# A change to a kernel

A Trainium2 kernel in Tile. Each change is traced through the code before it is run; then its result is given, and at the end why.

## The reference

~~~python
import numpy as np
import jax
import jax.numpy as jnp
def _softmax(x, axis=-1):
    return jax.nn.softmax(x, axis=axis)
def _gelu(x):
    return jax.nn.gelu(x, approximate=True)
def _silu(x):
    return jax.nn.silu(x)
def _sigmoid(x):
    return jax.nn.sigmoid(x)
def _layernorm(x, axis=-1, eps=1e-05):
    m = jnp.mean(x, axis=axis, keepdims=True)
    v = jnp.var(x, axis=axis, keepdims=True)
    return (x - m) / jnp.sqrt(v + eps)
def _scatter_add(tgt, idx, src, axis=0):
    return tgt.at[idx].add(src)
def _segment_sum(src, seg, n):
    return jax.ops.segment_sum(src, seg, n)
kernel_name = 'mk_gnn_preln_d2_gnn_r8_844b83'
def setup_inputs(seed: int=0):
    np.random.seed(seed)
    _w = jnp.asarray
    def _rec_inputs():
        import jax
        import jax.numpy as jnp
        _gk = jax.random.key(seed)
        x = -0.0002117 + 1 * jax.random.normal(jax.random.fold_in(_gk, 1), (6250, 512), jnp.float32)
        src = jax.random.randint(jax.random.fold_in(_gk, 2), (100000,), 0, 6250, jnp.int32)
        dst = jnp.minimum((6250 * jax.random.uniform(jax.random.fold_in(_gk, 3), (100000,)) ** 2.0).astype(jnp.int32), 49999)
        _o = jnp.argsort(dst, stable=True)
        src = src[_o]
        dst = dst[_o]
        edge_attr_8 = jax.random.uniform(jax.random.fold_in(_gk, 13), (100000, 8), jnp.float32, 0.0, 1)
        return (x, src, dst, edge_attr_8)
    x, src, dst, edge_attr_8 = _rec_inputs()
    def _L0_gnn_setup():
        import jax, jax.numpy as jnp
        import numpy as np
        N = 6250
        E = 100000
        IN_DIM = 512
        OUT_DIM = 64
        NUM_HEADS = 8
        NEG_SLOPE = 0.2
        key = jax.random.key(seed)
        ks = jax.random.split(key, 8)
        feat = jax.random.normal(ks[0], (N, IN_DIM), dtype=jnp.float32)
        dist = jax.random.uniform(ks[1], (E, NUM_HEADS), dtype=jnp.float32)
        src = jax.random.randint(ks[2], (E,), 0, N, dtype=jnp.int32)
        dst = jax.random.randint(ks[3], (E,), 0, N, dtype=jnp.int32)
        W = jax.random.normal(ks[4], (NUM_HEADS * OUT_DIM, IN_DIM), dtype=jnp.float32) / np.sqrt(IN_DIM)
        b = jax.random.normal(ks[5], (NUM_HEADS * OUT_DIM,), dtype=jnp.float32) * 0.01
        w_att_src = jax.random.normal(ks[6], (NUM_HEADS, OUT_DIM), dtype=jnp.float32)
        w_att_dst = jax.random.normal(ks[7], (NUM_HEADS, OUT_DIM), dtype=jnp.float32)
        return {'feat': feat, 'dist': dist, 'src': src, 'dst': dst, 'W': W, 'b': b, 'w_att_src': w_att_src, 'w_att_dst': w_att_dst}
    _L0_gnn_all = _L0_gnn_setup()
    _L0_gnn_in = {k: v for k, v in _L0_gnn_all.items() if k in ('W', 'b', 'w_att_src', 'w_att_dst')}
    del _L0_gnn_all
    def _L1_gnn_setup():
        import jax, jax.numpy as jnp
        import numpy as np
        N_NODES = 1250
        N_EDGES = 20000
        IN_DIM = 512
        OUT_DIM = 512
        LN_EPS = 1e-05
        key = jax.random.key(seed)
        k_x, k_src, k_ws, k_wn = jax.random.split(key, 4)
        x = jax.random.normal(k_x, (N_NODES, IN_DIM), dtype=jnp.float32)
        edge_src = jax.random.randint(k_src, (N_EDGES,), 0, N_NODES, dtype=jnp.int32)
        edge_dst = jnp.repeat(jnp.arange(N_NODES, dtype=jnp.int32), N_EDGES // N_NODES)
        deg = jnp.full((N_NODES,), float(N_EDGES // N_NODES), dtype=jnp.float32)
        scale = 1.0 / np.sqrt(IN_DIM)
        W_self = jax.random.normal(k_ws, (OUT_DIM, IN_DIM), dtype=jnp.float32) * scale
        W_neigh = jax.random.normal(k_wn, (OUT_DIM, IN_DIM), dtype=jnp.float32) * scale
        bias = jnp.zeros((OUT_DIM,), dtype=jnp.float32)
        gamma = jnp.ones((OUT_DIM,), dtype=jnp.float32)
        beta = jnp.zeros((OUT_DIM,), dtype=jnp.float32)
        return {'x': x, 'edge_src': edge_src, 'edge_dst': edge_dst, 'deg': deg, 'W_self': W_self, 'W_neigh': W_neigh, 'bias': bias, 'gamma': gamma, 'beta': beta}
    _L1_gnn_all = _L1_gnn_setup()
    _L1_gnn_in = {k: v for k, v in _L1_gnn_all.items() if k in ('W_self', 'W_neigh', 'bias', 'gamma', 'beta')}
    del _L1_gnn_all
    return {'x': x, 'src': src, 'dst': dst, 'edge_attr_8': edge_attr_8, 'L0_gnn_W': _L0_gnn_in['W'], 'L0_gnn_b': _L0_gnn_in['b'], 'L0_gnn_w_att_src': _L0_gnn_in['w_att_src'], 'L0_gnn_w_att_dst': _L0_gnn_in['w_att_dst'], 'L1_gnn_W_self': _L1_gnn_in['W_self'], 'L1_gnn_W_neigh': _L1_gnn_in['W_neigh'], 'L1_gnn_bias': _L1_gnn_in['bias'], 'L1_gnn_gamma': _L1_gnn_in['gamma'], 'L1_gnn_beta': _L1_gnn_in['beta']}
def reference(x, src, dst, edge_attr_8, L0_gnn_W, L0_gnn_b, L0_gnn_w_att_src, L0_gnn_w_att_dst, L1_gnn_W_self, L1_gnn_W_neigh, L1_gnn_bias, L1_gnn_gamma, L1_gnn_beta):
    import jax
    import jax.numpy as jnp
    def _L0_gnn_ref(feat, dist, src, dst, W, b, w_att_src, w_att_dst):
        import jax, jax.numpy as jnp
        import numpy as np
        N = 6250
        E = 100000
        IN_DIM = 512
        OUT_DIM = 64
        NUM_HEADS = 8
        NEG_SLOPE = 0.2
        h = jax.nn.leaky_relu(feat @ W.T + b, negative_slope=NEG_SLOPE)
        h = h.reshape(N, NUM_HEADS, OUT_DIM)
        e_src = jnp.sum(h * w_att_src, axis=-1)
        e_dst = jnp.sum(h * w_att_dst, axis=-1)
        e = jax.nn.leaky_relu(e_src[src] + e_dst[dst], negative_slope=NEG_SLOPE)
        m = jax.ops.segment_max(e, dst, num_segments=N)
        ex = jnp.exp(e - m[dst])
        s = jax.ops.segment_sum(ex, dst, num_segments=N)
        a = ex / s[dst] * dist
        msg = h[src] * a[:, :, None]
        out = jax.ops.segment_sum(msg, dst, num_segments=N)
        return out.reshape(N, NUM_HEADS * OUT_DIM)
    def _L1_gnn_ref(x, edge_src, edge_dst, deg, W_self, W_neigh, bias, gamma, beta):
        import jax, jax.numpy as jnp
        import numpy as np
        N_NODES = 1250
        N_EDGES = 20000
        IN_DIM = 512
        OUT_DIM = 512
        LN_EPS = 1e-05
        n = x.shape[0]
        h_self = jnp.einsum('nd,od->no', x, W_self)
        neigh_sum = jax.ops.segment_sum(x[edge_src], edge_dst, num_segments=n)
        neigh_mean = neigh_sum / jnp.maximum(deg, 1.0)[:, None]
        h_neigh = jnp.einsum('nd,od->no', neigh_mean, W_neigh)
        h = h_self + h_neigh + bias
        mu = jnp.mean(h, axis=-1, keepdims=True)
        var = jnp.mean(jnp.square(h - mu), axis=-1, keepdims=True)
        h = (h - mu) * jax.lax.rsqrt(var + LN_EPS)
        return h * gamma + beta
    deg = jnp.maximum(jax.ops.segment_sum(jnp.ones(dst.shape, jnp.float32), dst, num_segments=6250), 1.0)
    h = jnp.maximum(_layernorm(x, axis=-1), 0.0)
    x = x + _L0_gnn_ref(h, edge_attr_8, src, dst, L0_gnn_W, L0_gnn_b, L0_gnn_w_att_src, L0_gnn_w_att_dst)
    h = jnp.maximum(_layernorm(x, axis=-1), 0.0)
    x = x + _L1_gnn_ref(h, src, dst, deg, L1_gnn_W_self, L1_gnn_W_neigh, L1_gnn_bias, L1_gnn_gamma, L1_gnn_beta)
    return x
_drawn_inputs = setup_inputs
def setup_inputs(seed=0):
    import zlib
    import numpy as np
    out = dict(_drawn_inputs(seed))
    spreads = {'L1_gnn_bias': (0.0, 0.1), 'L1_gnn_gamma': (1.0, 0.2), 'L1_gnn_beta': (0.0, 0.1)}
    factors = {'L0_gnn_b': 8.0}
    for name, (base, spread) in spreads.items():
        noise = np.random.default_rng([zlib.crc32(name.encode()), seed]).standard_normal(out[name].shape)
        drawn = base * np.exp(spread * noise) if base else spread * noise
        out[name] = jnp.asarray(drawn.astype(out[name].dtype))
    for name, factor in factors.items():
        out[name] = (out[name] * factor).astype(out[name].dtype)
    return out
~~~

## The kernel

This version passes the check below. Parts that the changes do not touch are left out, as marked.

~~~python
from contextlib import ExitStack
import concourse.bass as bass
import concourse.tile as tile
from concourse import mybir
from concourse.bass import ds
from concourse._compat import with_exitstack
FT = mybir.dt.float32
FR = mybir.dt.float32r
I32 = mybir.dt.int32
AF = mybir.ActivationFunctionType
OP = mybir.AluOpType
AX = mybir.AxisListType
N, D, E, H = 6250, 512, 100000, 8
NT = 49
NP = 57 * 128
SPARE = 49
NQ = 4
NL = 196
ES = NL * 128
T = 3
NW = 66
M = 64
LA = 2
NB = 4
KR = 9
PADE = E + 25440
PADROW = NP - 1
S0, SA_, SB = 9, 6, 7
SLOT = {S0 + SB * a + b: a * SA_ + b for a in range(10) for b in range(SA_) if S0 + SB * a + b < NW}
TS = 6
LATES = 7
# ... lines 32 to 37 stand in the diff
EPS = 1e-5
@with_exitstack
def gnn_kernel(ctx, tc, x, srcp, dstp, attrp, wt0, b0, wsrc, wdst, wts, wtn, bias1, gamma1, beta1, out):
    nc = tc.nc
    V, A, G, S, P = nc.vector, nc.scalar, nc.gpsimd, nc.sync, nc.tensor
    order = ExitStack()
    order.enter_context(tc.manual_schedule())
    def dram(name, shape, dt=FT):
# ... lines 46 to 54 stand in the diff
    ps = ctx.enter_context(tc.tile_pool(name="ps", bufs=1, space=bass.MemoryType.PSUM))
    def bank(tag, bufs=1):
        if tag == "m":
            m_[0] ^= 1
            tag, bufs = ("b", "f")[m_[0]], 1
        return ps.tile([128, 512], FT, name="ps_" + tag, tag=tag, bufs=bufs)
    w_ = [0]
# ... lines 62 to 67 left out
    wp = pro.enter_context(tc.tile_pool(name="wp", bufs=1))
    A.preload_act_table_set("natural_log_exp_and_others")
    jp = wp.tile([128, 128], I32, name="jp")
    G.iota(jp, pattern=[[1, 128]], base=0, channel_multiplier=-1)
# ... lines 72 to 74 left out
    G.iota(iota, pattern=[[1, 256]], base=0, channel_multiplier=0, allow_small_or_imprecise_dtypes=True)
# ... lines 76 to 87 left out
    for i in range(2):
        t_ = con.tile([128, H + 1], FT, name=f"rhsf{i}")
        V.tensor_copy(t_, diag)
        rhsf.append(t_)
    exs = []
    for i in range(2):
        t_ = con.tile([128, T, NQ, H + 1], FT, name=f"ex{i}")
        V.memset(t_, 1.0)
        exs.append(t_)
    edb = []
    for i in range(6):
        t_ = con.tile([128, NQ * H], FT, name=f"edb{i}")
        G.memset(t_, 0.0)
        edb.append(t_)
    slc = con.tile([128, NS + 1, 12], FT, name="slc")
    pcol = con.tile([128, 1], FT, name="pcol")
    V.tensor_scalar(pcol, jp[:, 0:1], -1.0, None, op0=OP.mult)
    def pad_rows():
# ... lines 106 to 117 stand in the diff
        b2 = tmp.tile([128, D], FT, name="tmp_b")[0:2]
        eng.dma_start(b2, bass.AP(tensor=src.tensor, offset=src.offset, ap=[[0, 2], [1, D]]))
        return b2
    def split_rows(keep, tmp, b2, name, eng=V):
        hi = tmp.tile([128, D], FR, name="tmp_hi")[0:2]
        eng.tensor_copy(hi, b2)
        lo = tmp.tile([128, D], FT, name="tmp_lo")[0:2]
        eng.tensor_tensor(out=lo, in0=b2, in1=hi.bitcast(FT), op=OP.subtract)
        eng.tensor_scalar(b2, hi.bitcast(FT), ident[0:2, 0:1], None, op0=OP.mult)
        rows = keep.tile([2, D], FR, name=name + "_rows")
        eng.tensor_scalar(lo, lo, ident[0:2, 1:2], None, op0=OP.mult)
        eng.tensor_tensor(out=rows, in0=lo, in1=b2, op=OP.add)
        return rows
    def load_weight(tmp, w, name, eng=A):
        raw = tmp.tile([128, 4, D], FT, name=name + "_raw", bufs=1)
# ... lines 133 to 135 left out
    def split_weight(keep, raw, name, engs=(V, V, V, V)):
        hi = keep.tile([128, 4, D], FR, name=name + "_whi")
        lo = keep.tile([128, 4, D], FR, name=name + "_wlo")
        for k in range(4):
            A.activation(hi[:, k], raw[:, k], AF.Copy)
            engs[k].tensor_tensor(out=lo[:, k], in0=raw[:, k], in1=hi[:, k].bitcast(FT), op=OP.subtract)
        return hi, lo
    def rstd_of(pool, var, width, name, dest=None, n=None):
# ... lines 144 to 147 left out
        A.activation(y, v, AF.Ln)
        A.activation(y, y, AF.Exp, scale=-0.5)
# ... lines 150 to 172 left out
    dpool = pro.enter_context(tc.tile_pool(name="dpool", bufs=2))
    tmp = pro.enter_context(tc.tile_pool(name="tmp", bufs=1))
    sizes = [1, 3, 3, 2] + [5] * 8
    first = [sum(sizes[:g]) for g in range(len(sizes))]
    where = [(g, i) for g, n in enumerate(sizes) for i in range(n)]
    xg, mvg, rsg, nbg = {}, {}, {}, {}
    SPLIT = 2
    def load_x(g):
        n, t0 = sizes[g], first[g]
        xg[g] = dpool.tile([128, 5, D], FT, name="xg", bufs=4)
        S.dma_start(xg[g][:, 0:n], x[t0 * 128:(t0 + n) * 128].rearrange("(t p) d -> p t d", p=128))
# ... lines 184 to 189 left out
    for i, w in enumerate((wsrc, wdst)):
        S.dma_start(watt[:, i], bass.AP(tensor=w.tensor, offset=w.offset, ap=[[0, 128], [1, D]]))
    load_x(3)
    ip = pro.enter_context(tc.tile_pool(name="ip", bufs=1))
    bqi = ip.tile([128, 3], I32, name="bqi")
    S.dma_start(bqi, bass.AP(tensor=dstp.tensor, offset=dstp.offset + 1 + E // 4, ap=[[0, 128], [E // 4, 3]]),
# ... lines 196 to 208 left out
    def i_convert():
        A.activation(dnf, dn, AF.Copy)
        yield
        A.activation(dpf, dp, AF.Copy)
# ... lines 213 to 240 left out
    def i_load():
        for q in range(NQ):
            sreg[q] = 0 if q == 0 else S.value_load(sint[0:1, q:q + 1], min_val=0, max_val=E)
            for t_, src, o in ((sn, srcp, 0), (dnn, dstp, 1), (dpp, dstp, 0)):
                S.dma_start(t_[:, q], src[ds(sreg[q] + o, ES)].rearrange("(f p e) -> p f e", p=98, e=128))
# ... lines 246 to 250 left out
    def attr_load(c):
        nt = min(CH * T, NL - c * CH * T)
        AN[c] = attrs[0:NQ * CH * T]
        for q in range(NQ):
            S.dma_start(attrs[q * nt:(q + 1) * nt, :],
                        attrp[ds(sreg[q] + c * CH * T * 128, nt * 128), :].rearrange("(t e) h -> t (e h)", e=128))
# ... lines 257 to 262 left out
    def i_float():
        for a_, b_ in ((dnnf, dnn), (snf, sn), (dppf, dpp)):
            for q in range(0, NQ, 2):
                A.activation(a_[:, q:q + 2], b_[:, q:q + 2], AF.Copy)
                yield
    dstt = ip.tile([128, NQ, NL], FT, name="dstt")
    def i_turn(srcs, dest, f):
# ... lines 270 to 273 left out
        A.activation(dest[:, :, f * 98:f * 98 + 98], pv, AF.Copy)
        yield
    def i_pen():
        pen = ip.tile([98, NQ, 2, 128], FT, name="pen_n")
        G.tensor_tensor(out=pen, in0=dnnf, in1=dppf, op=OP.subtract)
        yield
        yield
        G.tensor_scalar(pen, pen, 0.0, -BIG, op0=OP.is_gt, op1=OP.mult)
# ... lines 282 to 289 stand in the diff
    br = ip.tile([1, NQ, NW], FT, name="br")
    bmx = ip.tile([1, NQ], FT, name="bmx")
    bbs = ip.tile([128, NQ, NW], FT, name="bbs")
    dfb = ip.tile([128, NQ, NW], FT, name="dfb")
    def i_base():
        V.tensor_copy(dfr, dstt[0:1, :, 0:NL:T])
        V.tensor_scalar(bmx, bhi[0:1, :], -float(M), 0.0, op0=OP.add, op1=OP.max)
        V.tensor_tensor(out=br, in0=dfr, in1=bmx.unsqueeze(2).to_broadcast([1, NQ, NW]), op=OP.min)
# ... lines 298 to 305 left out
    def i_spread():
        for row, dest in ((br, bbs), (dfr, dfb)):
            p = bank("z")
            pv = p[:, 0:NQ * NW]
            P.matmul(pv, ones[0:1, :], row.rearrange("p q w -> p (q w)"), start=True, stop=True)
# ... lines 311 to 313 left out
    def i_rel():
        w = NW - 1
        for q in range(NQ):
            p_, q2 = divmod(q, 2)
            G.tensor_tensor(out=dsr[:, 0:w, p_, :, q2], in0=dstt[:, q, 0:w * T].rearrange("p (w j) -> p w j", j=T),
                            in1=bbs[:, q, 0:w].unsqueeze(2).to_broadcast([128, w, T]), op=OP.subtract)
            G.tensor_tensor(out=dsr[:, w, p_, 0:1, q2], in0=dstt[:, q, w * T:w * T + 1], in1=bbs[:, q, w:w + 1],
                            op=OP.subtract)
            yield
    def i_shift():
        for q in range(NQ):
            p_, q2 = divmod(q, 2)
            r = slice(64 * q2, 64 * q2 + 64)
# ... lines 327 to 332 left out
        for q in range(NQ):
            V.tensor_tensor(out=rf, in0=dfb[:, q, 1:KR], in1=bbs[:, q, 0:KR - 1], op=OP.subtract)
            V.tensor_scalar(rm, rf, float(M - 1), qm[:, q:q + 1], op0=OP.is_le, op1=OP.mult)
            V.scalar_tensor_tensor(rf, rf, float(M * q + 1), rm, op0=OP.add, op1=OP.mult)
# ... lines 337 to 342 left out
    def i_slot1():
        G.iota(sl_at, pattern=[[SB, 10], [1, SA_]], base=S0, channel_multiplier=0, allow_small_or_imprecise_dtypes=True)
        G.iota(spare, pattern=[[0, 16], [1, 8]], base=SPARE, channel_multiplier=0, allow_small_or_imprecise_dtypes=True)
# ... lines 346 to 380 left out
    def i_slot2():
        p = bank("s")
        P.transpose(p[0:R, 0:R], sl["key"].to_broadcast([R, R]), ident[0:R, 0:R])
# ... lines 384 to 400 left out
    def i_slot3():
        p = bank("s")
        P.transpose(p[0:R, 0:R], sl["u"].to_broadcast([R, R]), ident[0:R, 0:R])
# ... lines 404 to 426 left out
    def i_flag():
# ... lines 428 to 435 left out
        V.tensor_tensor(out=wn, in0=wn, in1=b1.unsqueeze(2).to_broadcast([1, NQ, NW]), op=OP.min)
# ... lines 437 to 439 left out
        V.tensor_scalar(f[:, 1:2], f[:, 1:2], float(M - 1), None, op0=OP.is_gt)
# ... lines 441 to 443 left out
        V.tensor_scalar(f[:, 2:3], f[:, 2:3], float(M), None, op0=OP.is_lt)
# ... lines 445 to 451 left out
        V.tensor_scalar(f[:, 3:4], f[:, 3:4], float(ES), None, op0=OP.is_gt)
        V.tensor_scalar(f[:, 4:5], sl["tm"][0:1, NT - 1:NT], float(NS), None, op0=OP.is_ge)
        yield
        e1 = dstt[0:1, :, KR * T + LA:(NW - 1) * T:T]
        V.tensor_tensor(out=wn[:, :, 0:n], in0=e1, in1=b1.unsqueeze(2).to_broadcast([1, NQ, n]), op=OP.is_le)
# ... lines 457 to 472 left out
        for f in range(2):
            yield from i_turn(snf, idx, f)
        for f in (i_pen, i_attr, i_rel, i_shift, i_slot1, i_slot2, i_slot3, i_flag):
            yield from f()
    def by_act(t):
        return sizes[where[t][0]] == 5 and where[t][1] >= SPLIT
    def stats(t):
# ... lines 480 to 485 stand in the diff
            junk = dpool.tile([128, D], FT, name="junk_a", bufs=1)
            A.activation(junk, xg[g][:, i], AF.Copy, scale=-1.0 / D, accum_out=av[:, i, 0:1])
            A.activation(junk, xg[g][:, i], AF.Square, bias=av[:, i, 0:1], accum_out=av[:, i, 1:2])
        else:
            s6 = dpool.tile([128, 6], FT, name="s6")
            V.bn_stats(s6, xg[g][:, i])
            V.bn_aggr(mv[:, i], s6)
        if i == n - 1:
            work.append(scales(g))
    def scales(g):
        mv, av, n = mvg[g][0], mvg.pop(g)[-1], sizes[g]
        if by_act(first[g] + n - 1):
# ... lines 498 to 508 left out
    def norm(t):
        g, i = where[t]
        st["hn", t] = hn = dpool.tile([128, D], FT, name="hn")
        A.activation(hn, xg[g][:, i], AF.Identity, scale=rsg[g][:, i:i + 1], bias=nbg[g][:, i:i + 1])
    def turn(t):
# ... lines 514 to 517 left out
        hi = dpool.tile([128, 4, 128], FR, name="hi", bufs=4)
        A.activation(hi.rearrange("p k n -> p (k n)"), pt, AF.Relu)
        lo = dpool.tile([128, 4, 128], FR, name="lo", bufs=4)
# ... lines 521 to 530 left out
    def mult(t):
        pm = st.pop(("pm", t))
        raw = dpool.tile([128, D], FT, name="raw")
        A.activation(raw, pm, AF.Copy)
        hr = dpool.tile([128, RW + H], FT, name="hr", bufs=5)
        V.scalar_tensor_tensor(hr[:, 0:D], raw, 0.2, raw, op0=OP.mult, op1=OP.max)
        pr = dpool.tile([128, 2, D], FT, name="pr", bufs=3)
        (G if t < NT - 2 else V).tensor_tensor(out=pr, in0=hr[:, None, 0:D].to_broadcast([128, 2, D]), in1=watt, op=OP.mult)
        st["pr", t] = (pr, hr)
    def heads(t):
# ... lines 541 to 543 left out
        S.dma_start(ed_d[t * 128:(t + 1) * 128, :], hr[:, RW:RW + H])
# ... lines 545 to 576 left out
    for t in range(NT):
# ... lines 578 to 593 left out
        for _ in range(3 if t == 0 else 2):
            if seen < min(NT, t + LEAD) and where[seen][0] in xg:
# ... lines 596 to 611 left out
    c_iota, c_kj, c_aa, c_rec = cb[:, 0:M], cb[:, M:M + 128], cb[:, 192:384], cb[:, 384:384 + H + 1]
    V.tensor_copy(c_iota, iota[:, 0:M])
    V.tensor_copy(c_kj, kj)
    kp = ctx.enter_context(tc.tile_pool(name="kp", bufs=1))
    keep = kp.tile([128, LATES + 1, D], FT, name="keep")
    lay0 = ExitStack()
    gp = lay0.enter_context(tc.tile_pool(name="gp", bufs=1))
    penb = [gp.tile([NQ * H, T * 128 + 1], FT, name=f"penb{i}") for i in range(4)]
    gbuf = gp.tile([128, NB, NQ, T, RW], FT, name="gbuf")
    lp = lay0.enter_context(tc.tile_pool(name="lp", bufs=2))
    GT, ES_, OHs, OHTs, PEN, AT, ZP, E_, PB, ET, MF, MR, NX, EX, AA, WS, WC, CS, FP, FD, RS, F9, SA, AP_ = ({} for _ in range(24))
# ... lines 623 to 625 left out
    def base(k, q):
        k -= k % GRP[q]
        if (k, q) not in breg:
            breg[k, q] = S.value_load(btab[0:1, q, k:k + 1], min_val=0, max_val=N - M)
        return breg[k, q]
    def gather(k):
# ... lines 632 to 635 left out
        for q, j in tiles:
            c = k * T + j
            G.indirect_dma_start(out=g_[:, q, j, :], out_offset=None, in_=h0_d,
                                 in_offset=bass.IndirectOffsetOnAxis(ap=idx[:, q, c:c + 1], axis=0))
# ... lines 640 to 653 left out
    def attr_copy(k, h):
        if h in AP_:
            pv = AP_.pop(h)
            A.activation(AT[k // CH + 1][:, h:h + 4, 0:pv.shape[2]], pv, AF.Copy)
    def ed_tile(k, p):
        return edb[k // GRP[1] % 3 if p == 0 else 3 + k % 3]
    def load_edges(k):
        n = njof(k) * 128
        for p in range(2):
            if p == 0 and k % GRP[1]:
# ... lines 664 to 672 stand in the diff
        if nj == T:
            V.tensor_tensor(out=oh.rearrange("p a j b n -> p (a j b) n"),
                            in0=c_iota[:, None, :].to_broadcast([128, 4 * T, M]),
                            in1=dsr[:, k].rearrange("p a j b -> p (a j b)").unsqueeze(2).to_broadcast([128, 4 * T, M]),
                            op=OP.is_equal)
        else:
            for p in range(2):
                V.tensor_tensor(out=oh[:, p, 0], in0=c_iota[:, None, :].to_broadcast([128, 2, M]),
                                in1=dsr[:, k, p, 0, :].unsqueeze(2).to_broadcast([128, 2, M]), op=OP.is_equal)
    def carry_sel(k, dt=FT):
        CS[k] = cs = lp.tile([128, 2, 128], dt, name="cs")
        V.tensor_tensor(out=cs, in0=c_kj[:, None, :].to_broadcast([128, 2, 128]),
                        in1=shp[:, :, k:k + 1].to_broadcast([128, 2, 128]), op=OP.is_equal)
# ... lines 686 to 691 left out
    def front_copy(k, p):
        n = njof(k) * 128
        A.activation(OHTs[k][:, p, 0:n], FP.pop((k, p))[:, 0:n], AF.Copy)
# ... lines 695 to 705 left out
    def soft_pick(k):
        nj = njof(k)
        ES_[k] = es = lp.tile([128, T, NQ * H], FT, name="es")
        A.activation(es[:, 0:nj].rearrange("p j (q h) -> p j q h", q=NQ),
                     GT[k][:, :, 0:nj, D:RW].rearrange("p q j h -> p j q h"), AF.Copy)
    def soft_copy(k):
        n = njof(k) * 128
        E_[k] = e = lp.tile([NQ * H, T * 128], FT, name="e")
        A.activation(e[:, 0:n], ZP[k][0:NQ * H, 0:n], AF.Copy)
# ... lines 715 to 719 left out
    def max_ahead(k):
        n = min(LA, njof(k)) * 128
        NX[k] = nx = lp.tile([NQ * H, LA * 128], FT, name="nx", bufs=1)
# ... lines 723 to 738 left out
    def soft_back(k):
        ET[k] = t_ = lp.tile([128, 2, T * NQ * H], FT, name="et")
        w = njof(k) * NQ * H
        A.activation(t_[:, :, 0:w], PB[k][:, 0:2 * T * NQ * H].rearrange("p (i w) -> p i w", i=2)[:, :, 0:w], AF.Copy)
# ... lines 743 to 751 left out
    def soft_exp(k):
# ... lines 753 to 755 left out
        A.activation(ex[:, 0:nj, :, 0:H], e[:, 0:nj], AF.Exp)
# ... lines 757 to 774 left out
    def fac_exp(k):
        A.activation(FD[k][:, 3:4], FD[k][:, 2:3], AF.Exp)
    def fac_rows(k):
        RS[k] = rs = lp.tile([NQ * H, 256], FT, name="rsel", bufs=1)
# ... lines 779 to 786 left out
                     skip_group_check=True)
    def fac_rest(k):
        F9[k] = f9 = lp.tile([128, 2, H + 2], FT, name="f9")
        V.tensor_scalar(f9[:, :, H + 1], FP[k][:, :, H], -1.0, 1.0, op0=OP.mult, op1=OP.add)
    def fac_all(k):
        f9 = F9[k]
        V.tensor_tensor(out=f9[:, :, 0:H + 1], in0=FP.pop(k), in1=f9[:, :, H + 1:H + 2].to_broadcast([128, 2, H + 1]),
# ... lines 794 to 800 stand in the diff
                        in1=f9[:, :, 0:H].unsqueeze(3).to_broadcast([128, 2, H, D // H]), op=OP.mult)
        V.tensor_tensor(out=wc[:, :, D:AW], in0=ws[:, :, D:AW], in1=f9[:, :, 0:H + 1], op=OP.mult)
    BK, SV, A2 = {}, {}, {}
    IDLE = (NW - 3, NW - 2)
    def message(k, p, i):
        if i < njof(k) - (njof(k) == T and not (p and k in IDLE)):
            eng = G if p and i and k in IDLE else V
            q = slice(2 * p, 2 * p + 2)
            x4 = GT[k][:, q, i, 0:D].rearrange("p b (h d) -> p b h d", h=H)
            eng.tensor_tensor(out=x4, in0=x4, in1=(AA if eng is V else A2)[k][:, i, q].unsqueeze(3).to_broadcast([128, 2, H, D // H]),
                              op=OP.mult)
    def message_part(k):
        if njof(k) == T:
            x3 = GT[k][:, 0, T - 1, 0:D // 2].rearrange("p (h d) -> p h d", d=D // H)
            V.tensor_tensor(out=x3, in0=x3, in1=AA[k][:, T - 1, 0, 0:H // 2].unsqueeze(2).to_broadcast([128, H // 2, D // H]),
                            op=OP.mult)
    def message_act(k, p, i):
# ... lines 818 to 820 left out
        elif njof(k) == T:
            q2, h0 = divmod(4 * i, H)
            for h in range(h0, h0 + 4):
                x_ = GT[k][:, 2 * p + q2, T - 1, h * 64:h * 64 + 64]
                A.activation(x_, x_, AF.Copy, scale=A2[k][:, T - 1, 2 * p + q2, h:h + 1])
    def add_up(k, p, j):
# ... lines 827 to 834 left out
        for q2 in range(2):
            r = slice(64 * q2, 64 * q2 + 64)
            P.matmul(w[r, :], oh[:, p, j, q2], g_[:, 2 * p + q2, j, 0:D], start=(j == 0), stop=False, skip_group_check=True)
        for q2 in range(2):
            r = slice(64 * q2, 64 * q2 + 64)
            P.matmul(sv[r, p], oh[:, p, j, q2], ex[:, j, 2 * p + q2], start=(j == 0 and p == 0), stop=False,
                     skip_group_check=True)
    def finish(k, p):
        w, sv = BK.pop(p), SV[k]
        if k:
            c = WC[k] if k < KR else WS[k - 1]
            P.matmul(w, CS[k][:, p], c[:, p, 0:D], start=False, stop=True, skip_group_check=True)
            P.matmul(sv[:, p], CS[k][:, p], c[:, p, D:AW], start=False, stop=True, skip_group_check=True)
# ... lines 848 to 850 left out
    def evac(k, p):
        w, sv = BK.pop((k, p)), SV[k]
        if p == 0:
            WS[k] = lp.tile([128, 2, AW], FT, name="ws")
        A.activation(WS[k][:, p, 0:D], w, AF.Copy)
        if p:
            A.activation(WS[k][:, :, D:AW], sv, AF.Copy)
            for d_ in (OHs, EX, AA, A2, SV, WC, CS):
# ... lines 859 to 861 left out
    def store(k, p, acc, width):
        for q2 in range(2):
            q = 2 * p + q2
            if k % GRP[q] == GRP[q] - 1 or k == NW - 1:
                i_ = S.dma_start(acc[ds(base(k, q), M), :], WS[k][64 * q2:64 * q2 + 64, p, 0:width])
                for qq in range(q):
                    if (k, qq) in acc_st:
                        tc.declare_no_dep(i_.ins, acc_st[k, qq].ins, reason="rows of another stream")
                acc_st[k, q] = i_
                S.nop()
            if k + 5 < NW:
                base(k + 5, q)
    late0, late1, DONE = [], [], []
    def apart(i_, s, others):
        if s in LATE:
            for o in others:
                tc.declare_no_dep(i_.ins, o.ins, reason="rows of another slot")
            others.append(i_)
            S.nop()
# ... lines 881 to 891 stand in the diff
        if engs[0] is V:
            rec = c_rec[:, 0:H]
            V.tensor_copy(rec, slc[:, s, 0:H])
        engs[0].tensor_tensor(out=sa3, in0=sa3, in1=rec.unsqueeze(2).to_broadcast([128, H, D // H]), op=OP.mult)
        yield
        engs[1].tensor_tensor(out=sx, in0=sx, in1=sa[:, 0:D], op=OP.add)
        yield
    def slot_run(s, engs=(V, V)):
        r, sa, sx = SA.pop(s)
        V.tensor_scalar(slc[:, s, 0:H + 1], sa[:, D:AW], 1.0, None, op0=OP.max)
        yield
        V.reciprocal(slc[:, s, 0:H + 1], slc[:, s, 0:H + 1])
        yield
        yield from residual(s, sa, sx, engs)
        s6 = lp.tile([128, 6], FT, name="s6_0")
        V.bn_stats(s6, sx)
        yield
        mv = lp.tile([128, 2], FT, name="mv_0")
        V.bn_aggr(mv, s6)
        yield
# ... lines 912 to 922 stand in the diff
        base(0, q)
    for k in range(NB - 1):
        gather(k)
    def when(k, f, *a):
        if 0 <= k < NW:
            f(k, *a)
    def later(f, end=NW):
        return lambda k, *a: f(k, *a) if 0 < k < end else None
    def evac1(k):
        evac(k, 1)
        for p in range(2):
            store(k, p, acc0_d, AW)
# ... lines 935 to 939 left out
    LATE = list(range(NS - LATES, NS))
    STEPS = dict(
        FT0=(3, front_turn, 0), FT0c=(3, front_copy, 0), FT1=(2, front_turn, 1), FT1c=(2, front_copy, 1),
        FD=(2, front_dst), EC=(2, soft_pick), SS=(2, soft_src), EZ=(2, soft_copy), SCF=(2, max_before), NX=(2, max_ahead),
# ... lines 944 to 958 left out
    def late_x(i):
        ROW[LATE[i]] = r = S.value_load(tab[0:1, LATE[i]:LATE[i] + 1], min_val=0, max_val=NP - 128)
        S.dma_start(keep[:, i], x[ds(r, 128), :])
    last = none()
    ROW = {}
    for k in range(-4, NW + 1):
        sl_ = slot_run(slot(k - 3)) if slot(k - 3) is not None and slot(k - 3) not in LATE else none()
        c, kk = divmod(k, CH)
        when(k + 4, load_edges)
        if slot(k - 2) is not None and slot(k - 2) not in LATE:
# ... lines 969 to 981 left out
        if NW - 6 < k <= NW - 2:
            for i in range(2 * (k - NW + 5), min(2 * (k - NW + 6), LATES)):
# ... lines 984 to 987 left out
    late_sa = gbuf[:, (NW - 4) % NB].rearrange("p q j r -> p (q j r)")[:, 0:LATES * AW].rearrange("p (i c) -> p i c", c=AW)
    for i, s_ in enumerate(LATE):
        S.dma_start(late_sa[:, i], acc0_d[ds(ROW[s_], 128), :])
    run(last)
    for r, hs in DONE:
        S.dma_start(h1_d[ds(r, 128), :], hs)
    DONE.clear()
    lmv = lp.tile([128, LATES, 2], FT, name="lmv", bufs=1)
    LHALF = (range(0, 4), range(4, LATES))
    def late_part(i):
        return slc[:, LATE[i[0]]:LATE[i[-1]] + 1]
    def late_ones(i):
        c = late_part(i)[:, :, 0:H + 1]
        V.tensor_scalar(c, late_sa[:, i[0]:i[-1] + 1, D:AW], 1.0, None, op0=OP.max)
        V.reciprocal(c, c)
    def late_mult(i):
        sa = late_sa[:, i]
        if i % 3 == 2:
            for h in range(H):
                c = slice(h * 64, h * 64 + 64)
                A.activation(sa[:, c], sa[:, c], AF.Copy, scale=slc[:, LATE[i], h:h + 1])
        else:
            step(residual(LATE[i], sa, keep[:, i], (G, G)))
    def late_add(i):
        (V if i in (0, 1, 3, 6) else G).tensor_tensor(out=keep[:, i], in0=keep[:, i], in1=late_sa[:, i, 0:D], op=OP.add)
    def late_stats(i):
        s6 = lp.tile([128, 6], FT, name="s6_0")
        V.bn_stats(s6, keep[:, i])
        V.bn_aggr(lmv[:, i], s6)
    def late_scales(i):
        c, mv = late_part(i), lmv[:, i[0]:i[-1] + 1]
        yield from rstd_of(lp, mv[:, :, 1], LATES, "lt", c[:, :, 9], n=len(i))
        V.scalar_tensor_tensor(c[:, :, 10], mv[:, :, 0], -1.0, c[:, :, 9], op0=OP.mult, op1=OP.mult)
    def late_relu(i):
        sa, c = late_sa[:, i], slc[:, LATE[i]]
        A.activation(sa[:, 0:D], keep[:, i], AF.Relu, scale=c[:, 9:10], bias=c[:, 10:11])
        apart(S.dma_start(h1_d[ds(ROW[LATE[i]], 128), :], sa[:, 0:D]), LATE[i], late0)
# ... lines 1025 to 1058 left out
    def gather1(k):
        for p in range(2):
            GT[k, p] = g_ = g1.tile([128, 2, T, D], FT, name="g")
            for q2 in range(2):
                for j in range(njof(k)):
                    c = k * T + j
                    G.indirect_dma_start(out=g_[:, q2, j, :], out_offset=None, in_=h1_d[0:NT * 128, :],
                                         in_offset=bass.IndirectOffsetOnAxis(ap=idx[:, 2 * p + q2, c:c + 1], axis=0))
    lay1 = ExitStack()
    wp1 = ctx.enter_context(tc.tile_pool(name="wp1", bufs=1))
    g1 = lay1.enter_context(tc.tile_pool(name="gp1", bufs=5))
    own1 = wp1.tile([128, LATES, D], FT, name="own1")
    small = lay1.enter_context(tc.tile_pool(name="small1", bufs=5))
    with tc.tile_pool(name="raw1", bufs=1) as tmp:
# ... lines 1073 to 1075 left out
        for i, v in enumerate((gamma1, beta1)):
            S.dma_start(gb[:, i], bass.AP(tensor=v.tensor, offset=v.offset, ap=[[0, 128], [1, D]]))
# ... lines 1078 to 1082 left out
    lp = lay1.enter_context(tc.tile_pool(name="lp1", bufs=2))
    WS.clear()
    HL = {}
    def add_up1(k, p, j):
# ... lines 1087 to 1090 left out
        for q2 in range(2):
            P.matmul(BK[p][64 * q2:64 * q2 + 64, :], OHs[k][:, p, j, q2], GT[k, p][:, q2, j, :], start=(j == 0),
                     stop=False, skip_group_check=True)
    def finish1(k, p):
# ... lines 1095 to 1100 left out
        A.activation(WS[k][:, p], w, AF.Copy)
# ... lines 1102 to 1105 left out
            WS.pop(k - 2, None)
    def carry_split(k, p):
        hi = lp.tile([128, D], FR, name=f"chi{p}", bufs=1)
        lo = lp.tile([128, D], FR, name=f"clo{p}", bufs=1)
        V.tensor_copy(hi, WS[k][:, p])
        V.tensor_tensor(out=lo, in0=WS[k][:, p], in1=hi.bitcast(FT), op=OP.subtract)
        HL[k, p] = (hi, lo)
# ... lines 1113 to 1127 stand in the diff
        n = s - LATE[0]
        return own1[:, n] if n >= 0 else keep[:, LATES] if n == -1 else attrs[:, (n + 3) * D:(n + 4) * D]
    def own_run(s):
        r, hs = SA.pop(s)
        hi, lo = parts_of(0)
        turned(hs, "t", hi, lo)
        yield
# ... lines 1135 to 1139 left out
        A.activation(own, pm, AF.Copy)
        yield
    def parts_of(i):
        return [lp.tile([128, 4, 128], FR, name=f"{n_}{i}", bufs=1) for n_ in ("hi", "lo")]
    def turned(src, tag, hi, lo):
        pt = bank(tag)
        for k in range(4):
            P.transpose(pt[:, k * 128:k * 128 + 128], src[:, k * 128:k * 128 + 128], ident)
        A.activation(hi.rearrange("p k n -> p (k n)"), pt, AF.Copy)
# ... lines 1149 to 1169 stand in the diff
            A.activation(sa, sa, AF.Copy, scale=slc[:, s, 8:9])
    def slot1_run(s):
        r, hs, sx, sa = SA.pop(s)
        parts = []
        for i, (src, tag) in enumerate(((hs, "t"), (sa, "z"))):
            if src is not None:
                parts.append(parts_of(i))
# ... lines 1177 to 1187 left out
        if s in OWN:
            o = lp.tile([128, D], FT, name="o1")
            V.scalar_tensor_tensor(o, pm, slc[:, s, 8:9], OWN[s], op0=OP.mult, op1=OP.add)
# ... lines 1191 to 1202 left out
        A.activation(o, pm, AF.Identity, scale=y, bias=nb)
        eng = G if LATE[0] - 2 <= s < LATE[0] else V
        eng.tensor_tensor(out=sx, in0=sx, in1=gb[:, 1], op=OP.add)
        yield
        eng.tensor_tensor(out=o, in0=o, in1=gb[:, 0], op=OP.mult)
        eng.tensor_tensor(out=o, in0=o, in1=sx, op=OP.add)
        DONE.append((r, o))
        yield
    def put_out():
        for r, o in DONE:
            S.dma_start(out[ds(r, 128), :], o)
        DONE.clear()
    NLATE = len(LATE)
# ... lines 1216 to 1222 left out
    def late_sums(i):
        s = LATE[i]
        r = S.value_load(tab[0:1, s:s + 1], min_val=0, max_val=NP - 128)
        y, sx = piece(), keep[:, i]
        S.dma_start(y, acc1_d[ds(r, 128), :])
        LT[i] = dict(s=s, r=r, y=y, sx=sx)
    def late_beta(i):
        G.tensor_tensor(out=LT[i]["sx"], in0=LT[i]["sx"], in1=gb[:, 1], op=OP.add)
    def late_turn(i):
# ... lines 1232 to 1236 left out
        A.activation(v["hi"].rearrange("p k n -> p (k n)"), pt, AF.Copy)
# ... lines 1238 to 1245 left out
    def late_stats(i):
# ... lines 1247 to 1249 left out
        V.scalar_tensor_tensor(v["y"], v["pm"], slc[:, v["s"], 8:9], OWN[v["s"]], op0=OP.mult, op1=OP.add)
# ... lines 1251 to 1273 left out
    def late_norm(i):
        v = LT[i]
        A.activation(v["y"], v["y"], AF.Identity, scale=v["rs"], bias=v["nb"])
    def late_end(i):
        v = LT.pop(i)
        (V if i == NLATE - 1 else G).tensor_tensor(out=v["y"], in0=v["y"], in1=gb[:, 0], op=OP.mult)
        (V if i > 2 else G).tensor_tensor(out=v["y"], in0=v["y"], in1=v["sx"], op=OP.add)
        apart(S.dma_start(out[ds(v["r"], 128), :], v["y"]), v["s"], late1)
# ... lines 1282 to 1285 left out
    for k in range(5):
        for q in range(NQ):
            base(k, q)
    def at(w, f):
        if slot(w) is not None:
            return f(slot(w))
        return none()
    free = [k for k in range(1, NW) if slot(k - 2) is None]
    own_at = dict(zip(free, [*LATE, *range(NS - LATES - 3, NS - LATES)]))
    def early(w, f):
        return at(w, f) if slot(w) not in LATE else none()
    last = none()
# ... lines 1298 to 1307 stand in the diff
        when(k, add_up1, 0, 1)
        step(last)
        step(sl_)
        when(k, add_up1, 0, 2)
        step(last)
        when(k, finish1, 0)
        when(k, store, 0, acc1_d, D)
# ... lines 1315 to 1329 left out
        when(k, store, 1, acc1_d, D)
        when(k, carry_split, 1)
        when(k + 1, carry_sel, FR)
        run(last)
        put_out()
        if k < NW - 2:
            step(sl_)
        early(k - 1, slot1_mean)
        run(pre)
        last = sl_
# ... lines 1340 to 1346 stand in the diff
            add_up1(k, p, j)
        finish1(k, p)
        store(k, p, acc1_d, D)
    for i in range(NLATE):
        late_sums(i)
    step(last)
    step(sl_)
# ... lines 1354 to 1374 left out
        while step(a) or step(b):
            step(b)
        late(late_end, i - 4)
    lay1.close()
    order.close()
    lp = ctx.enter_context(tc.tile_pool(name="lp2", bufs=2))
    fv = nc.values_load(flag[0:1, 0:1], min_val=0, max_val=1)
# ... lines 1382 to 1394 stand in the diff
                                 in_offset=bass.IndirectOffsetOnAxis(ap=ix, axis=0))
        def put(table, ix, src):
            G.indirect_dma_start(out=table, out_offset=bass.IndirectOffsetOnAxis(ap=ix, axis=0), in_=src, in_offset=None)
        def ends(r):
            ix = lp.tile([128, 2], I32, name="gix")
            S.dma_start(ix[:, 0:1], srcp[ds(r, 128)].rearrange("(p o) -> p o", o=1), allow_slow_non_contiguous=True)
            S.dma_start(ix[:, 1:2], dstp[ds(r + 1, 128)].rearrange("(p o) -> p o", o=1), allow_slow_non_contiguous=True)
            V.tensor_scalar(ix[:, 1:2], ix[:, 1:2], NT * 128 - 1, None, op0=OP.min)
            df = lp.tile([128, 1], FT, name="gdf")
            V.tensor_copy(df, ix[:, 1:2])
            pt = bank("t")
            P.transpose(pt[:, 0:128], df.to_broadcast([128, 128]), ident)
            eq = lp.tile([128, 128], FT, name="geq")
            V.tensor_scalar(eq, pt[:, 0:128], df, None, op0=OP.is_equal)
            return ix, eq
        def logit(ix):
            hg = lp.tile([128, RW], FT, name="ghg")
            fetch(hg, h0_d, ix[:, 0:1])
            e = lp.tile([128, H], FT, name="ge")
            fetch(e, ed_d, ix[:, 1:2])
            V.tensor_tensor(out=e, in0=e, in1=hg[:, D:RW], op=OP.add)
            V.scalar_tensor_tensor(e, e, 0.2, e, op0=OP.mult, op1=OP.max)
            return hg, e
        def add_rows(acc, ix, eq, src, width):
            cur = lp.tile([128, AW], FT, name="gcur")
            fetch(cur[:, 0:width], acc, ix[:, 1:2])
            w = bank("w", 2)
            P.matmul(w, eq, src[:, 0:D], start=True, stop=True)
            V.tensor_tensor(out=cur[:, 0:D], in0=cur[:, 0:D], in1=w, op=OP.add)
            if width > D:
                w2 = bank("s")
                P.matmul(w2[:, 0:width - D], eq, src[:, D:width], start=True, stop=True)
                V.tensor_tensor(out=cur[:, D:width], in0=cur[:, D:width], in1=w2[:, 0:width - D], op=OP.add)
            put(acc, ix[:, 1:2], cur[:, 0:width])
        with tc.For_i(0, NE * 128, 128) as r:
            ix, eq = ends(r)
            hg, e = logit(ix)
            pen = lp.tile([128, 128], FT, name="gpen")
            V.tensor_scalar(pen, eq, BIG, -BIG, op0=OP.mult, op1=OP.add)
            mh = lp.tile([128, H], FT, name="gmh")
            et = lp.tile([128, 128], FT, name="get")
            for h in range(H):
                pz = bank("z")
                P.transpose(pz[:, 0:128], e[:, h:h + 1].to_broadcast([128, 128]), ident)
                V.tensor_tensor(out=et, in0=pz[:, 0:128], in1=pen, op=OP.add)
                V.tensor_reduce(mh[:, h:h + 1], et, axis=AX.X, op=OP.max)
            mc = lp.tile([128, H], FT, name="gmc")
            fetch(mc, mx_d, ix[:, 1:2])
            V.tensor_tensor(out=mc, in0=mc, in1=mh, op=OP.max)
            put(mx_d, ix[:, 1:2], mc)
        with tc.For_i(0, NE * 128, 128) as r:
            ix, eq = ends(r)
            hg, e = logit(ix)
            mc = lp.tile([128, H], FT, name="gmc")
            fetch(mc, mx_d, ix[:, 1:2])
            V.tensor_tensor(out=e, in0=e, in1=mc, op=OP.subtract)
            ms_ = lp.tile([128, AW], FT, name="gms")
            A.activation(ms_[:, D:D + H], e, AF.Exp)
            V.memset(ms_[:, D + H:AW], 1.0)
            ga = lp.tile([128, H], FT, name="gat")
            S.dma_start(ga, attrp[ds(r, 128), :])
            V.tensor_tensor(out=ga, in0=ga, in1=ms_[:, D:D + H], op=OP.mult)
# ... lines 1457 to 1477 stand in the diff
_INS = ["x", "srcp", "dstp", "attrp", "wt0", "b0", "wsrc", "wdst", "wts", "wtn", "bias1", "gamma1", "beta1"]
def layout(x, src, dst, edge_attr_8, L0_gnn_W, L0_gnn_b, L0_gnn_w_att_src, L0_gnn_w_att_dst, L1_gnn_W_self,
           L1_gnn_W_neigh, L1_gnn_bias, L1_gnn_gamma, L1_gnn_beta):
    import numpy as np
    c = np.ascontiguousarray
    src, dst = np.asarray(src), np.asarray(dst)
    return dict(
        x=np.pad(np.asarray(x), ((0, NP - N), (0, 0))),
# ... lines 1486 to 1491 left out
def kernel(**inputs):
# ... lines 1493 to 1498 left out
    out = nc.dram_tensor("out", (NP, D), FT, kind="ExternalOutput").ap()
# ... lines 1500 to 1503 left out
~~~

## The check

Each version is built for the chip and then run in the instruction-level simulator with its race detector on. The run must end, and the outputs must be finite and agree with the reference within bounds. A version can fail by a data race, a semaphore race, a deadlock, NaN or inf, wrong values, a read of memory that it has not written, or a refusal by the build. The simulator fills memory that was never written with NaN and refuses most reads of bytes that still belong to an earlier tile. Tile gives a tile its slot at its first write; tiles of one tag take their slots in the order in which the code first writes them, while other ready work may be reordered; a deadlock over slots is found when the kernel is built.

## Change 1, to the kernel above

~~~diff
--- before.py
+++ after.py
@@ -32,6 +32,7 @@
 NS = len(SLOT) + TS
 RW = 520
 AW = 521
+XO, SO, RA = 528, 1040, 1552
 GRP = (4, 2, 1, 1)
 CH = 10
 BIG = 1.0e38
@@ -46,9 +47,9 @@
         return nc.dram_tensor(name, shape, dt, kind="Internal").ap()
     h0_d = dram("h0_d", [NT * 128, RW])
     ed_d = dram("ed_d", [NT * 128, H])
-    pen_d = dram("pen_d", [NQ * H, ES + 128])
-    acc0_d = dram("acc0_d", [NP, AW])
-    acc1_d = dram("acc1_d", [NP, D])
+    pen_d = dram("pen_d", [NQ, ES + 128])
+    acc_d = dram("acc_d", [NP, RA])
+    acc0_d, x_d, acc1_d = acc_d[:, 0:AW], acc_d[:, XO:XO + D], acc_d[:, SO:SO + D]
     h1_d = dram("h1_d", [NP, D])
     con = ctx.enter_context(tc.tile_pool(name="con", bufs=1))
     m_ = [0]
@@ -106,12 +107,12 @@
         zrow = wp.tile([128, D + 16], FT, name="zrow")
         G.memset(zrow, 0.0)
         a, n = divmod(NP - N, 128)
-        for acc, w in ((acc0_d, AW), (acc1_d, D)):
+        for acc, w in ((acc0_d, AW), (x_d, D), (acc1_d, D)):
             for i in range(a):
                 S.dma_start(acc[N + i * 128:N + i * 128 + 128, :], zrow[:, 0:w])
                 yield
             S.dma_start(acc[N + a * 128:NP, :], zrow[:n, 0:w])
-        S.dma_start(pen_d[:, ES:ES + 128], zrow[0:NQ * H, 0:128])
+        S.dma_start(pen_d[:, ES:ES + 128], zrow[0:NQ, 0:128])
     ones2 = con.tile([2, 128], FR, name="ones2")
     V.tensor_copy(ones2, ones[0:2, :])
     def load_rows(tmp, src, eng=A):
@@ -282,8 +283,7 @@
         yield
         for q in range(NQ):
             for f in range(2):
-                S.dma_start(pen_d[q * H:q * H + H, f * ES // 2:(f + 1) * ES // 2].rearrange("h (p e) -> p h e", e=128),
-                            pen[:, q, None, f].to_broadcast([98, H, 128]))
+                S.dma_start(pen_d[q, f * ES // 2:(f + 1) * ES // 2].rearrange("(p e) -> p e", e=128), pen[:, q, f])
             yield
         yield
     dfr = ip.tile([1, NQ, NW], FT, name="dfr")
@@ -480,6 +480,8 @@
         g, i = where[t]
         n = sizes[g]
         if i == 0:
+            r = slice(first[g] * 128, (first[g] + n) * 128)
+            S.dma_start(x_d[r].rearrange("(t p) d -> p t d", p=128), xg[g][:, 0:n])
             mvg[g] = [dpool.tile([128, 5, 2], FT, name=n_) for n_ in ("mv", "av")[0:1 + (n == 5)]]
         mv, av = mvg[g][0], mvg[g][-1]
         if by_act(t):
@@ -664,9 +666,12 @@
                 continue
             eb = ed_tile(k, p)
             for q2 in range(2):
-                S.dma_start(eb[64 * q2:64 * q2 + 64, (2 * p + q2) * H:(2 * p + q2 + 1) * H], ed_d[ds(base(k, 2 * p + q2), M), :])
+                for a, b in ((0, M - 3), (M - 3, M)):
+                    S.dma_start(eb[64 * q2 + a:64 * q2 + b, (2 * p + q2) * H:(2 * p + q2 + 1) * H],
+                                ed_d[ds(base(k, 2 * p + q2) + a, b - a), :])
         PEN[k] = pn = penb[k % 4]
-        S.dma_start(pn[:, 0:n + 1], pen_d[:, k * T * 128:k * T * 128 + n + 1])
+        row = pen_d[:, k * T * 128:k * T * 128 + n + 1]
+        S.dma_start(pn[:, 0:n + 1], bass.AP(tensor=row.tensor, offset=row.offset, ap=[row.ap[0], [0, H], row.ap[1]]))
     def onehot(k, bufs=5):
         nj = njof(k)
         OHs[k] = oh = lp.tile([128, 2, T, 2, M], FT, name="oh", bufs=bufs)
@@ -794,7 +799,7 @@
                         op=OP.add)
     def rescale(k):
         f9 = F9.pop(k)
-        WC[k] = wc = lp.tile([128, 2, AW], FT, name="wc", bufs=1)
+        WC[k] = wc = lp.tile([128, 2 * AW], FT, name="sa0", bufs=3).rearrange("p (a c) -> p a c", a=2)
         ws = WS[k - 1]
         V.tensor_tensor(out=wc[:, :, 0:D].rearrange("p a (h d) -> p a h d", h=H),
                         in0=ws[:, :, 0:D].rearrange("p a (h d) -> p a h d", h=H),
@@ -881,11 +886,9 @@
     def slot_load(s, r=None):
         if r is None:
             r = S.value_load(tab[0:1, s:s + 1], min_val=0, max_val=NP - 128)
-        sa = lp.tile([128, AW], FT, name="sa0")
-        S.dma_start(sa, acc0_d[ds(r, 128), :])
-        sx = lp.tile([128, D], FT, name="sx", bufs=3) if s + 1 != LATE[0] else keep[:, LATES]
-        S.dma_start(sx, x[ds(r, 128), :])
-        SA[s] = (r, sa, sx)
+        sa = lp.tile([128, 2 * AW], FT, name="sa0", bufs=3)[:, 0:SO]
+        S.dma_start(sa, acc_d[ds(r, 128), 0:SO])
+        SA[s] = (r, sa, sa[:, XO:SO])
     def residual(s, sa, sx, engs=(V, V)):
         sa3 = sa[:, 0:D].rearrange("p (h d) -> p h d", h=H)
         rec = slc[:, s, 0:H]
@@ -912,11 +915,12 @@
         y = yield from rstd_of(lp, mv[:, 1:2], 1, "s0", slc[:, s, 9:10])
         V.scalar_tensor_tensor(slc[:, s, 10:11], mv[:, 0:1], -1.0, y, op0=OP.mult, op1=OP.mult)
         yield
-        A.activation(sx, sx, AF.Relu, scale=y, bias=slc[:, s, 10:11])
+        hs = sx if s + 1 != LATE[0] else keep[:, LATES]
+        A.activation(hs, sx, AF.Relu, scale=y, bias=slc[:, s, 10:11])
         if s + 1 == LATE[0]:
-            DONE.append((r, sx))
+            DONE.append((r, hs))
         else:
-            S.dma_start(h1_d[ds(r, 128), :], sx)
+            S.dma_start(h1_d[ds(r, 128), :], hs)
     def none():
         return iter(())
     for q in range(NQ):
@@ -1113,15 +1117,13 @@
     def slot1_load(s, r=None):
         if r is None:
             r = S.value_load(tab[0:1, s:s + 1], min_val=0, max_val=NP - 128)
-        s0 = lp.tile([128, D], FT, name="s0_1")
-        S.dma_start(s0, acc0_d[ds(r, 128), 0:D])
-        sx = lp.tile([128, D], FT, name="sx1", bufs=4)
-        S.dma_start(sx, x[ds(r, 128), :])
-        SA[s] = (r, s0, sx)
+        sr = lp.tile([128, RA], FT, name="sr", bufs=3)
+        S.dma_start(sr, acc_d[ds(r, 128), :])
+        SA[s] = (r, sr[:, 0:D], sr[:, XO:XO + D], sr[:, SO:SO + D])
     OWN = {}
     def own_load(s):
         r = S.value_load(tab[0:1, s:s + 1], min_val=0, max_val=NP - 128)
-        hs = lp.tile([128, D], FT, name="hs")
+        hs = lp.tile([128, RA], FT, name="sr", bufs=3)[:, 0:D]
         S.dma_start(hs, h1_d[ds(r, 128), :])
         SA[s] = (r, hs)
     def own_place(s):
@@ -1149,21 +1151,16 @@
         V.tensor_tensor(out=lo.rearrange("p k n -> p (k n)"), in0=pt, in1=hi.rearrange("p k n -> p (k n)").bitcast(FT),
                         op=OP.subtract)
     def slot1_pre(s):
-        r, s0, sx = SA.pop(s)
+        r, s0, sx, sa = SA.pop(s)
         yield from residual(s, s0, sx)
         if s in OWN:
-            SA[s] = (r, None, sx)
+            SA[s] = (r, None, sx, sa)
             yield
             return
-        hs = lp.tile([128, D], FT, name="hs")
+        hs = s0
         A.activation(hs, sx, AF.Relu, scale=slc[:, s, 9:10], bias=slc[:, s, 10:11])
-        SA[s] = (r, hs, sx)
-        yield
-    def slot1_sums(s):
-        r, hs, sx = SA.pop(s)
-        sa = lp.tile([128, D], FT, name="sa")
-        S.dma_start(sa, acc1_d[ds(r, 128), :])
         SA[s] = (r, hs, sx, sa)
+        yield
     def slot1_mean(s):
         sa = SA[s][3]
         if s not in OWN:
@@ -1298,10 +1295,9 @@
     for k in range(-1, NW - 1):
         if k + 1 in own_at:
             own_load(own_at[k + 1])
-        early(k - 1, slot1_sums)
-        early(k, slot1_load)
+        early(k - 1, slot1_load)
         sl_ = own_run(own_at[k]) if k in own_at else early(k - 2, slot1_run)
-        pre = early(k, slot1_pre)
+        pre = early(k - 1, slot1_pre)
         when(k, add_up1, 0, 0)
         step(last)
         step(sl_)
@@ -1340,7 +1336,6 @@
         if k >= 0:
             when(k + 3, gather1)
     k = NW - 1
-    early(k - 1, slot1_sums)
     sl_ = early(k - 2, slot1_run)
     for p in range(2):
         for j in range(T):
@@ -1382,13 +1377,15 @@
     with tc.If(fv > 0):
         NE = -(-E // 128)
         mx_d = dram("mx_d", [NT * 128, H])
+        all0_d = dram("all0_d", [NP, AW])
+        all1_d = dram("all1_d", [NP, D])
         rows = lp.tile([128, AW], FT, name="grow", bufs=1)
         V.memset(rows, 0.0)
         low = lp.tile([128, H], FT, name="glow", bufs=1)
         V.memset(low, -BIG)
         with tc.For_i(0, NT * 128, 128) as r:
-            S.dma_start(acc0_d[ds(r, 128), :], rows)
-            S.dma_start(acc1_d[ds(r, 128), :], rows[:, 0:D])
+            S.dma_start(all0_d[ds(r, 128), :], rows)
+            S.dma_start(all1_d[ds(r, 128), :], rows[:, 0:D])
             S.dma_start(mx_d[ds(r, 128), :], low)
         def fetch(dest, table, ix):
             G.indirect_dma_start(out=dest, out_offset=None, in_=table,
@@ -1457,21 +1454,22 @@
             V.tensor_tensor(out=ms_[:, 0:D].rearrange("p (h d) -> p h d", h=H),
                             in0=hg[:, 0:D].rearrange("p (h d) -> p h d", h=H),
                             in1=ga.unsqueeze(2).to_broadcast([128, H, D // H]), op=OP.mult)
-            add_rows(acc0_d, ix, eq, ms_, AW)
+            add_rows(all0_d, ix, eq, ms_, AW)
         with tc.For_i(0, NT * 128, 128) as r:
+            S.dma_start(acc0_d[ds(r, 128), :], all0_d[ds(r, 128), :])
             slot_load(NS, r)
             run(slot_run(NS))
         with tc.For_i(0, NE * 128, 128) as r:
             ix, eq = ends(r)
             hg = lp.tile([128, D], FT, name="ghh")
             fetch(hg, h1_d, ix[:, 0:1])
-            add_rows(acc1_d, ix, eq, hg, D)
+            add_rows(all1_d, ix, eq, hg, D)
         with tc.For_i(0, NT * 128, 128) as r:
+            S.dma_start(acc1_d[ds(r, 128), :], all1_d[ds(r, 128), :])
             slot_load(NS, r)
             run(slot_run(NS))
             slot1_load(NS, r)
             run(slot1_pre(NS))
-            slot1_sums(NS)
             slot1_mean(NS)
             run(slot1_run(NS))
             put_out()
~~~

### Trace

1. Hunks in order.
- Constants XO=528, SO=1040, RA=1552.
- DRAM: `pen_d` becomes [4, 25216]; `acc0_d`, `x_d`, `acc1_d` become column views 0:521, 528:1040, 1040:1552 of `acc_d` [7296, 1552].
- `pad_rows` zeroes `x_d` too; its pen tail write covers 4 rows.
- `i_pen` writes each stream once.
- `stats` stores `xg[g]` to `x_d`.
- `load_edges` splits the `ed_d` load into 61+3 rows and reads `pen_d` with a zero step.
- `rescale` puts `wc` in tag "sa0", now bufs=3.
- `slot_load` is one DMA of 1040 columns.
- `slot_run` writes `hs`, which for one slot is `keep[:, LATES]`.
- `slot1_load` and `own_load` share tag "sr", bufs=3; `slot1_sums` is gone; load and pre move to slot(k-1).
- The fallback accumulates in `all0_d`/`all1_d` and copies.

2. Column map: 528+512=1040 and 1040+512=1552, so the views are disjoint. Columns 521:528 belong to none.

3. Who writes `x_d`? `sizes` sums to 1+3+3+2+40=49, so `stats` writes rows 0..6271. NP-N=1046 gives a=8, n=22, so the pad writes cover 6250..7295. Rows 6250..6271 are written twice, both times zero, because `layout` pads x. Tile orders overlapping writes, and either order gives zero. All 7296 rows have a writer, given that the `pad_rows` generator is drained; its driver is left out, and it has eight more yields.

4. Does the `x_d` store endanger `xg`? It is a further reader of a slot with bufs=4. The next `load_x` into that slot waits for it, and the store comes earlier on S, so there is no cycle.

5. `pen_d`: ES=196*128=25088, half is 12544=98*128. `pen[:, q, f]` is [98,128] and the destination view is [98,128]. On the read, k=65 starts at 24960 with n=128 and takes 129 columns, ending at 25089; the last one is column 25088, zeroed by the `zrow[0:NQ, 0:128]` write. The source AP is [[25216,4],[0,8],[1,n+1]] against destination [32,n+1]. Element order is q then h, and pen rows were q*8+h, so values match. Does the builder accept 3 dims against 2? Element counts agree (4*8=32). The Trainium skill allows a repeated DMA source ("A source may repeat (a broadcast)"), and the destination is a plain partition walk. It does not state a shape-equality check, so this remains a small residual risk.

6. `ed_d` split: (0,61) and (61,64) cover all 64 rows. Base is at most N-M=6186, so the end is 6250, below 6272. Partition starts 61 and 125 are DMA destinations, and no engine operand starts there. The two destinations are disjoint.

7. Tag "sa0", layer 0. `wc` is allocated for k below KR=9. Slots begin at window S0=9. The omitted step table decides exact phases, but `WC` for k=8 is consumed by `finish(8, ...)`, while the first slot run, `slot(k - 3)`, is at k=12, with the load around k=11. For slots: iteration k loads slot(k-2), runs slot(k-3), and finishes the previous one as `last`. Three tiles are live, equal to bufs=3, the same depth that `sx` had. The fourth load waits for the h1 store or reads of a `last` written one iteration earlier, so it can be met.

8. Slices: `sa` is 1042 wide cut to 1040; `sa[:, D:AW]` is 512:521 and `sx` is 528:1040. `residual` reads 0:512 and updates `sx` in place, without overlap. The late slots still load x and acc0 separately.

9. Slot 47: `hs = keep[:, LATES]` replaces the load into it. `DONE.append((r, hs))` is drained before layer 1, and `own_place(47)` later overwrites `keep[:, LATES]` under tracked dependencies. 48+6=54 is the last late index, so nothing else uses it.

10. The gap: `S.dma_start(sa, acc_d[ds(r, 128), 0:SO])` copies columns 521:528, which no printed line writes. Does the NaN reach arithmetic? Readers of the tile are 0:512, 512:521 and 528:1040; in "sr" 0:512, 528:1040, 1040:1552. No compute operand or stored slice touches 521:528. h1 and out receive only 512 computed columns. The fill is copied, then abandoned. Those bytes belong to no earlier DRAM tile, and the SBUF destination is freshly written. If the simulator objected to the DMA read itself, this would fail; a NaN fill is a device for detection at use. This stays the riskiest access.

11. Tag "sr", layer 1. At iteration k, `own_load(own_at[k+1])` needs slot(k-1) None, while `slot1_load` needs it present, so there is one tile per iteration. `own_at` fills k=1..10 (slots 48..54, then 45..47). The first slot load is at k=10, slot 0. A tile loaded at k is run at k+1 and finished as `last` at k+2. At k=12 the live loads are 10, 11 and 12, three; the load at 13 waits on work issued in iteration 12 from `last`. Outputs live in `o`, so `put_out` holds none. The last slot, window 63, loads at k=64 and runs at k=65 through `early(k - 2, slot1_run)`; window 64 has no slot, so nothing is missed.

12. Are sums complete at load? The removed `early(k - 1, slot1_sums)` stood directly before the new `early(k - 1, slot1_load)`, so acc1 is read after the same stores. The acc0 and x parts were complete from layer 0. The DMA's wait on acc1 stores is tracked on `acc_d`; in `store`, `declare_no_dep` names only stores of the same k, never a load.

13. `slot1_mean` precedes `run(pre)` and both now name slot(k-1). It reads `SA[s][3]`, and the load already left a 4-tuple. If omitted lines 1315-1329 step `pre` once or twice, `SA.pop(s)` would leave no entry for `slot1_mean`; three steps restore it. The printed lines contain no `step(pre)`, so unstepped is the reading that they support.

14. `hs = s0`: `residual` reads s0 for the add before `A.activation(hs, sx, ...)` overwrites it. That is a tracked WAR between VectorE and ScalarE. The OWN branch stores `(r, None, sx, sa)`, and `slot1_run` unpacks four. The own tuple stays two wide for `own_run`.

15. Space. Layer 0: 2*2084+3*2048+4168=14480 becomes 3*4168=12504. Layer 1: (2+4+2+2)*2048=20480 becomes 3*6208=18624. Fallback: 30792 becomes 31128, after layer pools closed.

16. Fallback: indirect tables are whole tensors, `all0_d` rows are zeroed first, then copied to `acc0_d` before `slot_load(NS, r)`. `x_d` is never altered. `slot1_load` follows the `acc1_d` copy, with tracked order.

17. Weighing. No printed line yields a certain fault. Riskiest is the copy of columns 521:528, closed by `SA[s] = (r, sr[:, 0:D], sr[:, XO:XO + D], sr[:, SO:SO + D])` and `sa[:, XO:SO]`, which keep the gap out of every operand. Behind it come the 3-D pen source and the unseen stepping of `pre`. The forecast is a pass.

Verdict before the run: it passes the check (chance of passing: 74 in 100).

### Result

The version produced NaN or inf.

~~~text
NonfiniteError: acc_d has 896 nan elements, 0.6730769230769231%
~~~

## Trying a fix

The message counts 896 NaN elements in `acc_d`, 0.673 percent of what was read. 896 is 128 rows times 7 columns, and 896 over that share is 133120, which is 128 times 1040: the read is the source of `S.dma_start(sa, acc_d[ds(r, 128), 0:SO])`. The seven columns are 521:528, between the end of `acc0_d` at `AW` and the start of `x_d` at `XO`; no printed store reaches them. Step 10 named this copy, but let it pass because no operand uses the gap; the DMA read itself is checked. `XO, SO, RA = 528, 1040, 1552` set it off, and `slot1_load` would read the same gap. A repair has to leave no unwritten column inside what a load reads. Packing the three views cures both loads and the fallback without another store to order.

~~~diff
--- before.py
+++ after.py
@@ -33,5 +33,5 @@
 RW = 520
 AW = 521
-XO, SO, RA = 528, 1040, 1552
+XO, SO, RA = 521, 1033, 1545
 GRP = (4, 2, 1, 1)
 CH = 10
~~~

The views become 0:521, 521:1033 and 1033:1545, so every column of both loads belongs to a written view. The `sa0` tile of 1042 columns still holds 1033, and `sr` shrinks. Operands now start at odd fp32 elements, which is element-aligned, as `c[:, p, 0:D]` with p of 1 already is. What remains is a fault hidden behind the first load. That is a modest risk. Chance of passing: 84 in 100.

The patched version passed the check.

The run confirms that the packed layout passes, a result of the simulator and not of a chip. The patch cures the fault: both loads now read columns that all lie inside a written view. It adds no store or wait and keeps the merged table and the single loads; only the padded start offsets are given up. Zeroing columns 521:528 beside the `pad_rows` writes, over all rows, would be another place to mend, untested.

## Why change 1 failed

The rule comes from the message: a DMA source that still holds the NaN fill is reported, even if nothing later computes on it. Before the change `acc0_d` was a table of exactly `AW` columns and x was read from the kernel's input, so neither load could span a gap.

By the printed code a chip's results would not be harmed: the gap's bytes would be copied into tile columns that no printed operand or store uses.

The trace in hindsight. Step 10 went wrong. It quoted the right DMA, stated that no printed line writes columns 521:528, and then asked only whether the NaN reaches arithmetic. It called the fill "a device for detection at use", although a DMA read is itself a use. The stated check fails a version by NaN or inf and by a read of memory that it has not written. Step 2 had the gap, and 528 − 521 = 7 unwritten columns inside `0:SO` were enough to forecast the failure. Step 10 even named the condition under which the version fails, and left it as a risk. Step 17 then said that "No printed line yields a certain fault", though the load in `slot_load` does, and claimed that the slices "keep the gap out of every operand", which is untrue of the DMA's source operand.

The doubts about the zero-step pen source in step 5 and the stepping of `pre` in step 13 concern code that the patched version keeps, and it passed; neither was a fault for the check.

To carry over. When separate DRAM tables are merged into one with padded column offsets and a load is widened across them, check that every element inside the load, padding columns included, is written before the load. In this checker a DMA that reads an unwritten gap fails, even if the copied gap is never used.
